# A change to a kernel

A Trainium2 kernel in Tile. Each change is traced through the code before it is run; then its result is given, and at the end why.

## The kernel

This version passes the check below. Parts that the changes do not touch are left out, as marked.

~~~python
from contextlib import ExitStack
from itertools import groupby
import concourse.bass as bass
import concourse.tile as tile
from concourse import mybir
from concourse._compat import with_exitstack
F32 = mybir.dt.float32
BF16 = mybir.dt.bfloat16
U8 = mybir.dt.uint8
U32 = mybir.dt.uint32
I32 = mybir.dt.int32
AF = mybir.ActivationFunctionType
ALU = mybir.AluOpType
AX = mybir.AxisListType
P = 128
B = 8
S = 128
D = 256
NC = D // P
T = B * S
# ... lines 21 to 27 left out
C_ID, C_LE, C_GT, C_CAUS, C_BO16, C_ONES = 0, 128, 256, 384, 512, 640
C_HM16, C_HM8, C_IOTA, C_COST, C_FREQ, C_NST = 768, 776, 792, 800, 808, 812
# ... lines 30 to 34 left out
def mm(nc, out, pairs):
    for i, (lhsT, rhs) in enumerate(pairs):
        nc.tensor.matmul(out, lhsT, rhs, start=(i == 0), stop=(i == len(pairs) - 1))
class Ctx:
    def __init__(self, nc, tc, a):
        self.nc, self.tc, self.a = nc, tc, a
        self.turn = 0
    def evac(self, out, in_):
        self.turn += 1
        if self.turn % 2:
            self.nc.scalar.copy(out, in_)
        else:
            self.nc.vector.tensor_copy(out, in_)
    def psum(self, shape, dtype, tag, bufs):
        if self.scores:
            tag, bufs = (tag, self.scores[tag]) if tag in self.scores else ("tr", self.scores["tr"])
        return self.ps.tile(list(shape), dtype, tag=tag, name=f"ps_{tag}", bufs=bufs)
    def mmt(self, shape=(P, 512), dtype=F32):
        return self.psum(shape, dtype, "mm", 4)
    def trt(self, shape=(P, 4, P), dtype=F32):
        return self.psum(shape, dtype, "tr", 2)
    def ot(self, shape=(P, D)):
        return self.psum(shape, F32, "o", 2)
    def pot(self):
        return self.psum((P, 4, P), F32, "po", 1)
    def banks(self, scores=None):
        self.bank.close()
        self.turn += 1
        self.scores = scores
        self.ps = self.bank.enter_context(
            self.tc.tile_pool(name=f"ps{self.turn}", bufs=2, space=bass.MemoryType.PSUM, reuse_waits="tile")
# ... lines 66 to 68 left out
    def weights(self, pack, rows=None):
        nc = self.nc
        w = self.wp.tile([P, W_COLS], F32, tag="w", name="w", bufs=2)
        if pack.shape[0] == P:
            nc.sync.dma_start(w[:, 0 : pack.shape[1]], pack)
        else:
            nc.sync.dma_start(w[:, 0 : pack.shape[0]], pack.partition_broadcast(P))
        if rows is not None:
            m = rows.shape[0]
            r = self.wp.tile([P, R_COLS], F32, tag="r", name="r", bufs=2)
            nc.sync.dma_start(r[:, 0:m], rows.partition_broadcast(P))
            return w, r
        return w
    def exp_table(self, keep=True):
        ins = self.nc.scalar.preload_act_table_set("natural_log_exp_and_others")
        if keep:
            self.tc.keep_in_program_order(ins)
    def rsqrt(self, out, x):
        nc = self.nc
        t = self.sm.tile(list(x.shape), F32, name="rs_t", bufs=4)
        nc.scalar.activation(t, x, AF.Ln)
        nc.scalar.activation(out, t, AF.Exp, scale=-0.5)
        nc.vector.tensor_tensor(t, out, out, ALU.mult)
        nc.vector.scalar_tensor_tensor(t, t, -0.5, x, ALU.mult, ALU.mult)
        nc.vector.scalar_tensor_tensor(out, t, 1.5, out, ALU.add, ALU.mult)
    def stream(self, pack):
        w = self.wp.tile([P, ST_COLS], F32, tag="st", name="st", bufs=2)
        self.nc.sync.dma_start(w[:, 0 : pack.shape[1]], pack)
        return w
    def norm(self, bias=None):
        nc, x = self.nc, self.x
        stats = self.sm.tile([P, B, 6], F32, name="ln_stats")
        mv = self.sm.tile([P, B, 2], F32, name="ln_mv")
        rstd = self.sm.tile([P, B], F32, name="ln_rstd")
        for b in range(B):
            nc.vector.bn_stats(stats[:, b, :], x[:, b, :])
            nc.vector.bn_aggr(mv[:, b, :], stats[:, b, :])
        var = self.sm.tile([P, B], F32, name="ln_var")
        nc.vector.tensor_scalar(var, mv[:, :, 1], 1e-05, None, ALU.add)
        self.exp_table()
        self.rsqrt(rstd, var)
        xn = self.xp.tile([P, B, D], F32, name="xn", bufs=1)
        xnT = self.xp.tile([P, NC, T], F32, name="xnT", bufs=1)
        for b in range(B):
            nc.vector.tensor_scalar(
                xn[:, b, :], x[:, b, :], mv[:, b, 0:1], rstd[:, b : b + 1], ALU.subtract, ALU.mult
            )
            if bias is not None:
                nc.gpsimd.tensor_tensor(x[:, b, :], x[:, b, :], bias, ALU.add)
        for g in range(2):
            for c in range(NC):
                pt = self.trt()
                for j in range(4):
                    nc.tensor.transpose(pt[:, j, :], xn[:, 4 * g + j, c * P : (c + 1) * P], self.ident)
                self.evac(xnT[:, c, g * 512 : (g + 1) * 512], pt.rearrange("p j t -> p (j t)"))
        return xn, xnT
    def add_x(self, b, y):
        self.nc.vector.tensor_tensor(self.x[:, b, :], y, self.x[:, b, :], ALU.add)
def tok(b):
    return slice(b * S, (b + 1) * S)
def scores(k, psc, q, kb):
    for r in range(4):
        rows = slice(32 * r, 32 * r + 32)
        rhs = kb[rows]
        n = rhs.shape[1] * rhs.shape[2]
        k.nc.tensor.matmul(psc(r, n), q[rows], rhs, start=True, stop=True)
# ... lines 135 to 138 left out
        pt = k.trt()
# ... lines 140 to 142 left out
def l0_attn(k):
# ... lines 144 to 148 left out
    _, xnT = k.norm(bp)
    H, HD = 16, 16
    with k.tc.tile_pool(name="l0a", bufs=2) as wk_:
        qT = wk_.tile([P, NC, T], F32, name="qT", bufs=1)
        kb = wk_.tile([P, NC, 2, T], F32, name="kb", bufs=1)
# ... lines 154 to 160 left out
        for g in range(2):
            ts_ = slice(g * 512, (g + 1) * 512)
            for o in range(NC):
                pm = k.mmt()
                mm(nc, pm, [(wq[:, c, o * P : (o + 1) * P], xnT[:, c, ts_]) for c in range(NC)])
                nc.scalar.activation(qT[:, o, ts_], pm, AF.Identity, bias=bq[:, o : o + 1])
                pm = k.mmt()
                mm(nc, pm, [(wk[:, c, o * P : (o + 1) * P], xnT[:, c, ts_]) for c in range(NC)])
                nc.scalar.activation(
                    kb[:, o, 0, ts_], pm, AF.Identity, bias=bkm[:, o, 0:1], scale=k.m16[:, 0:1]
# ... lines 171 to 174 left out
        for b in range(B):
            pv = k.ot()
            mm(nc, pv, [(xnT[:, c, tok(b)], wv[:, c, :]) for c in range(NC)])
            for o in range(NC):
                cs = slice(o * P, (o + 1) * P)
                nc.vector.tensor_tensor(
                    va[:, b, 2 * o : 2 * o + 2, :, 0:HD].rearrange("p j r d -> p r j d"),
                    pv[:, cs].rearrange("p (r j d) -> p r j d", r=4, d=HD),
                    bv[:, cs].rearrange("p (r j d) -> p r j d", r=4, d=HD),
                    ALU.add,
                )
        caus = k.c[:, C_CAUS : C_CAUS + P].unsqueeze(1).to_broadcast([P, H, P])
        k.banks({"tr": 2, "po": 1, "o": 1})
# ... lines 188 to 193 stand in the diff
            s = S_[b] = wk_.tile([P, 4, 4, P], F32, name="s", bufs=4)
            sv = s.rearrange("p r g t -> p (r g) t")
            nc.vector.tensor_tensor(sv, psc.rearrange("p r (g t) -> p (r g) t", t=P), caus, ALU.add)
        def less_max(b):
            sv = S_[b].rearrange("p r g t -> p (r g) t")
            mx = k.sm.tile([P, H], F32, name="mx")
            nc.vector.tensor_reduce(mx, sv, AX.X, ALU.max)
            nc.gpsimd.tensor_tensor(sv, sv, mx.unsqueeze(2).to_broadcast([P, H, P]), ALU.subtract)
        def values(b):
            po = PO[b] = k.pot()
            def use(g, pT):
# ... lines 205 to 209 left out
        def exp(b):
            sf = S_[b].rearrange("p r g t -> p (r g t)")
            nc.scalar.activation(sf, sf, AF.Exp, scale=HD**-0.5)
        def copied(b):
            OS[b] = back(k, wk_, PO[b])
        def turn(b):
            PB[b] = back_turned(k, OS[b])
        def divided(b):
            pb = PB[b].rearrange("p g (r e) -> p g r e", e=32)
            rec = k.sm.tile([P, 4, 4], F32, name="rec")
            nc.vector.reciprocal(rec, pb[:, :, :, HD])
# ... lines 221 to 229 left out
        def project(b):
            ov = OB[b].rearrange("p o r j d -> p (o r j d)").rearrange("p (t s) -> p s t", s=2)
            py = PY[b] = k.ot()
            mm(nc, py, [(ov[:, s_, :], wp[:, s_, :]) for s_ in range(2)])
        in_step(
            k, B,
            (3, copied), (3, turn), (0, score), (3, divided), (0, less_max),
# ... lines 237 to 249 left out
def all_turned(k, wk_, src, copies):
    out = []
    for g in range(4):
        pt = k.trt()
        for r in range(4):
            k.nc.tensor.transpose(pt[:, r, :], src(g)[:, r, :], k.ident)
        out.append(wk_.tile([P, 4, P], F32, name="pT", bufs=5))
# ... lines 257 to 267 left out
def in_step(k, n, *stages):
    with k.tc.manual_schedule():
        for t in range(n + max(lag for lag, _ in stages)):
            for lag, f in stages:
                if 0 <= t - lag < n:
                    f(t - lag)
def l0_xattn(k):
# ... lines 275 to 279 left out
    _, xnT = k.norm(r[:, 0:256])
    H, HD = 32, 8
    with k.tc.tile_pool(name="l0x", bufs=2) as wk_, ExitStack() as inner:
        pr = inner.enter_context(k.tc.tile_pool(name="l0xp", bufs=2))
# ... lines 284 to 301 left out
        qT = wk_.tile([P, NC, T], F32, name="qT", bufs=1)
# ... lines 303 to 357 left out
        wk_ = inner.enter_context(k.tc.tile_pool(name="l0xa", bufs=2, reuse_waits="tile"))
        k.banks({"tr": 3, "po": 1})
        SC, PT = {}, {}
        S_, PO, OS, PB, OB, OT, PY = {}, {}, {}, {}, {}, {}, {}
# ... lines 362 to 374 left out
        def score(u):
# ... lines 376 to 388 left out
        def turn_p(u):
# ... lines 390 to 405 left out
        def last(f):
            return lambda u: f(u // NC) if u % NC else None
        def copied(b):
            OS[b] = back(k, wk_, PO[b])
        def turn(b):
            PB[b] = back_turned(k, OS[b])
# ... lines 412 to 439 left out
def l0_ffn(k):
# ... lines 441 to 444 left out
    with k.tc.tile_pool(name="l0f", bufs=2) as wk_:
# ... lines 446 to 461 left out
        wg, wv = (wb[:, m, :].rearrange("p (c n) -> p c n", c=NC) for m in range(2))
        wo = wb[:, 2, :].rearrange("p (c n) -> p c n", c=8)
        for _ in range(4):
            next(pieces)
        x = k.x
        stats = k.sm.tile([P, B, 6], F32, name="ln_stats")
        mv = k.sm.tile([P, B, 2], F32, name="ln_mv")
        rstd = k.sm.tile([P, B], F32, name="ln_rstd")
# ... lines 470 to 474 left out
        xn = k.xp.tile([P, B, D], F32, name="xn", bufs=1)
# ... lines 476 to 484 left out
        nc.vector.tensor_reduce(gx, xn, AX.X, ALU.max, apply_absolute_value=True)
# ... lines 486 to 502 left out
        for b in range(B):
# ... lines 504 to 533 left out
            py = k.ot()
            mm(nc, py, [(hT[:, c, :], wo[:, c, :]) for c in range(8)])
            nc.vector.scalar_tensor_tensor(x[:, b, :], py, gh, x[:, b, :], ALU.mult, ALU.add)
def l1_attn(k):
# ... lines 538 to 541 left out
    H, HD = 16, 16
    with k.tc.tile_pool(name="l1a", bufs=2) as wk_:
# ... lines 544 to 551 left out
        _, xnT = k.norm()
        G = 4
        for b0 in range(0, B, G):
# ... lines 555 to 590 left out
            for i in range(G):
                zT = wk_.tile([P, NC, P], F32, name="zT")
                turned(k, z[:, i, :], lambda g0, m: zT, NC)
                py = k.ot()
                mm(nc, py, [(zT[:, c, :], wof[:, c, :]) for c in range(NC)])
                k.add_x(b0 + i, py)
def folds(k, pool):
# ... lines 598 to 613 left out
    for name, to, wv_at, wo_at, kv in (("p4", k.wvo1, 1536, 2048, KV_ALL), ("p10", k.wvo3, 1280, 1536, KV_HALF)):
        n = max(kv) + 1
        for hg in range(4):
# ... lines 617 to 621 left out
            for g in range(2):
# ... lines 623 to 626 left out
                at = 4 * hg + 2 * g
# ... lines 628 to 641 left out
class Heads:
    def __init__(self, k, wk_, wvo):
        self.k, self.wk, self.wvo = k, wk_, wvo
        self.p, self.pT, self.uT, self.po = {}, {}, {}, {}
    def bank(self, tag, shape=(P, 4, P), bufs=1):
        return self.k.ps.tile(list(shape), F32, tag=tag, name="ps_" + tag, bufs=bufs)
    def sbuf(self, name, bufs=1):
        return self.wk.tile([P, 4, P], F32, name=name, bufs=bufs)
    def turn_p(self, u):
        k = self.k
        pt = self.bank("tr", bufs=2)
        p = self.p.pop(u)
        for j in range(4):
            k.nc.tensor.transpose(pt[:, j, :], p[:, j, :], k.ident)
        self.pT[u] = self.sbuf("pT")
        k.nc.scalar.copy(self.pT[u], pt)
    def mix(self, u):
        k = self.k
        pu = self.bank("u")
        mm(k.nc, pu, [(k.cx[:, u // 4, :], self.pT.pop(u))])
        self.uT[u] = self.sbuf("uT", 2)
        k.nc.scalar.copy(self.uT[u], pu)
    def output(self, u):
        k = self.k
        b, hg = divmod(u, 4)
        if hg == 0:
            self.po[b] = self.bank("o", (P, D), 2)
        uT = self.uT.pop(u)
# ... lines 670 to 673 left out
        if hg == 3:
            k.add_x(b, self.po.pop(b))
def l1_xattn(k):
    nc, a = k.nc, k.a
    HD = 128
# ... lines 679 to 681 left out
    nc.vector.tensor_tensor(gqk, g2[:, 0:1], g2[:, 1:2], ALU.mult)
    with (
        k.tc.tile_pool(name="l1x", bufs=2, reuse_waits="tile") as wk_,
        k.tc.tile_pool(name="l1xw", bufs=1, reuse_waits="tile") as wp,
    ):
        wvo = wp.tile([P, 16, D], F32, name="wvo")
        wkk = wp.tile([P, 4, 512], F32, name="wkk")
        wq = wp.tile([P, 4, NC, 512], F32, name="wq")
        for hg in range(4):
            nc.sync.dma_start(wq[:, hg].rearrange("p c n -> p (c n)"), a["p4"][hg][:, 0:1024])
        for hg in range(4):
# ... lines 693 to 698 stand in the diff
        Q, K, R, QN, KN, QT, KT, SC = ({} for _ in range(8))
        def queries(u):
            b, hg = divmod(u, 4)
            Q[u] = h.bank("q")
            mm(nc, Q[u], [(xnT[:, c, tok(b)], wq[:, hg, c, :]) for c in range(NC)])
        def keys(u):
            b, hg = divmod(u, 4)
            K[u] = h.bank("k")
            mm(nc, K[u], [(k.ctxT[:, b, :], wkk[:, hg, :])])
        def squares(u, of, n):
            if n == 0:
                R[u] = k.sm.tile([P, 2, 4], F32, name="rqk", bufs=3)
            sq = h.sbuf("sq", 2)
            nc.scalar.activation(sq, of[u], AF.Square)
            nc.vector.tensor_reduce(R[u][:, n, :], sq, AX.X, ALU.add)
        def norms(u):
            x = R.pop(u).rearrange("p n j -> p (n j)")
            nc.vector.tensor_scalar(x, x, 1.0 / HD, 1e-05, ALU.mult, ALU.add)
            r = k.sm.tile([P, 2, 4], F32, name="rqk1")
            k.rsqrt(r.rearrange("p n j -> p (n j)"), x)
            for n, (src, dst, name) in enumerate(((Q, QN, "qn"), (K, KN, "kn"))):
                dst[u] = h.sbuf(name)
                nc.vector.tensor_tensor(
                    dst[u], src.pop(u), r[:, n, :].unsqueeze(2).to_broadcast([P, 4, P]), ALU.mult
                )
        def turn(u, src, dst, name):
            pt = h.bank("tr", bufs=2)
            t = src.pop(u)
            for j in range(4):
                nc.tensor.transpose(pt[:, j, :], t[:, j, :], k.ident)
            dst[u] = h.sbuf(name)
            if src is QN:
                nc.scalar.copy(dst[u], pt)
            else:
                nc.scalar.activation(dst[u], pt, AF.Copy, scale=gqk)
        def score(u):
            SC[u] = h.bank("sc")
            for j in range(4):
                mm(nc, SC[u][:, j, :], [(QT[u][:, j, :], KT[u][:, j, :])])
            del QT[u], KT[u]
        def soften(u):
            psc = SC.pop(u)
            mx = k.sm.tile([P, 4], F32, name="mx")
            nc.vector.tensor_reduce(mx, psc, AX.X, ALU.max)
            s = h.p[u] = h.sbuf("s", 3)
            nc.vector.tensor_tensor(s, psc, mx.unsqueeze(2).to_broadcast([P, 4, P]), ALU.subtract)
            nc.scalar.activation(s, s, AF.Exp, scale=HD**-0.5)
            sums = k.sm.tile([P, 4], F32, name="sums")
# ... lines 747 to 757 stand in the diff
    top = k.sm.tile([P, B, 8], F32, name="top")
    idx = k.sm.tile([P, B, 8], U32, name="idx")
    idf = k.sm.tile([P, B, 8], F32, name="idf")
    for b in range(B):
        nc.vector.max(top[:, b, :], probs[:, b, :])
        nc.vector.max_index(idx[:, b, :], top[:, b, :], probs[:, b, :])
    nc.vector.tensor_copy(idf, idx)
    iota = k.c[:, C_IOTA : C_IOTA + 8].unsqueeze(1).to_broadcast([P, B, 8])
    hots = []
    for n in range(2):
        hot = k.sm.tile([P, B, 8], F32, name=f"hot{n}")
        nc.vector.tensor_tensor(hot, iota, idf[:, :, n].unsqueeze(2).to_broadcast([P, B, 8]), ALU.is_equal)
        hots.append(hot)
    return top, hots
def softmax_small(k, lg, probs):
    nc = k.nc
    n = lg.shape[2]
    mx = k.sm.tile([P, B], F32, name="gmx")
    nc.vector.tensor_reduce(mx, lg, AX.X, ALU.max)
    nc.vector.tensor_tensor(lg, lg, mx.unsqueeze(2).to_broadcast([P, B, n]), ALU.subtract)
    nc.scalar.activation(lg, lg, AF.Exp)
    nc.vector.tensor_reduce(mx, lg, AX.X, ALU.add)
    nc.vector.reciprocal(mx, mx)
    nc.vector.tensor_tensor(probs, lg, mx.unsqueeze(2).to_broadcast([P, B, n]), ALU.mult)
# ... lines 782 to 787 stand in the diff
        w = k.moe.tile([P, MOE_COLS], F32, name=f"moe{n}", bufs=1)
        for e in range(EXPERTS):
# ... lines 790 to 863 stand in the diff
    w1, w3 = k.moe_w or moe_weights(k)
    with k.tc.tile_pool(name="l1f", bufs=2, reuse_waits="tile") as wk_:
# ... lines 866 to 906 stand in the diff
        def up(i):
            at = WH[i] = nc.tensor.value_load(whose[0:1, i : i + 1], min_val=0, max_val=(E - 1) * 1024)
            xT = XT.pop(i)
            p1 = bank("h1", (P, I), 2)
            mm(nc, p1, [(xT[:, c, :], w1[:, bass.ds(at + c * I, I)]) for c in range(NC)])
            sl = wk_.tile([P, I], F32, name="sl")
            nc.scalar.activation(sl, p1, AF.Silu)
            p3 = bank("h3", (P, I), 2)
            mm(nc, p3, [(xT[:, c, :], w3[:, bass.ds(at + c * I, I)]) for c in range(NC)])
            H[i] = wk_.tile([P, 4, P], F32, name="h")
            nc.vector.tensor_tensor(H[i].rearrange("p c t -> p (c t)"), p3, sl, ALU.mult)
        def turn(i):
            pt = bank("t", (P, 4, P))
            h = H.pop(i)
            for c in range(4):
                nc.tensor.transpose(pt[:, c, :], h[:, c, :], k.ident)
            HT[i] = wk_.tile([P, 4, P], F32, name="hT")
            nc.scalar.copy(HT[i], pt)
        def down(i):
            at = WH.pop(i)
# ... lines 927 to 948 stand in the diff
    wqkv = w[:, 0:1536].rearrange("p (c n) -> p c n", c=NC)
    wo = w[:, 1536:2048].rearrange("p (c n) -> p c n", c=NC)
    dp = w[:, 2048:2050]
    _, xnT = k.norm()
    with k.tc.tile_pool(name="l2a", bufs=2) as wk_:
        dec = k.sm.tile([P, 2], F32, name="dec")
        nc.scalar.activation(dec, dp, AF.Exp, scale=-1.0)
        nc.vector.tensor_scalar(dec, dec, 1.0, None, ALU.add)
        nc.vector.reciprocal(dec, dec)
        dt_ = wk_.tile([P, NC, B, S], F32, name="dect", bufs=1)
        nst = k.c[:, C_NST : C_NST + S].unsqueeze(1).to_broadcast([P, B, S])
        for o in range(NC):
            nc.vector.tensor_scalar(dt_[:, o, :, :], nst, dec[:, o : o + 1], None, ALU.mult)
        qT = wk_.tile([P, NC, T], F32, name="qT", bufs=1)
        kT = wk_.tile([P, NC, T], F32, name="kT", bufs=1)
        kvT = wk_.tile([P, NC, T], F32, name="kvT", bufs=1)
        for o in range(NC):
            for g in range(2):
                ts_ = slice(g * 512, (g + 1) * 512)
                for n, dst in ((0, qT), (1, kT), (2, kvT)):
                    pm = k.mmt()
                    cs = slice(n * D + o * P, n * D + (o + 1) * P)
                    mm(nc, pm, [(wqkv[:, c, cs], xnT[:, c, ts_]) for c in range(NC)])
                    if n < 2:
                        t = wk_.tile([P, 512], F32, name="t")
                        nc.vector.tensor_scalar(t, pm, 0.0, None, ALU.min)
                        nc.scalar.activation(t, t, AF.Exp)
                        nc.vector.scalar_tensor_tensor(dst[:, o, ts_], pm, 0.0, t, ALU.max, ALU.add)
                    else:
                        nc.vector.tensor_tensor(dst[:, o, ts_], pm, kT[:, o, ts_], ALU.mult)
            rkv = wk_.tile([P, T], F32, name="rkv")
            rks = wk_.tile([P, T], F32, name="rks")
            dd = dt_[:, o, :, :].rearrange("p b s -> p (b s)")
            nc.vector.tensor_tensor_scan(rkv, dd, kvT[:, o, :], 0.0, ALU.mult, ALU.add)
            nc.vector.tensor_tensor_scan(rks, dd, kT[:, o, :], 0.0, ALU.mult, ALU.add)
            nc.gpsimd.tensor_tensor(rks, rks, qT[:, o, :], ALU.mult)
            nc.gpsimd.tensor_tensor(rkv, rkv, qT[:, o, :], ALU.mult)
            for g in range(2):
                ts_ = slice(g * 512, (g + 1) * 512)
                pd = k.mmt()
# ... lines 989 to 993 left out
        for b in range(B):
            py = k.ot()
            mm(nc, py, [(qT[:, c, tok(b)], wo[:, c, :]) for c in range(NC)])
            k.add_x(b, py)
def l2_xattn(k):
# ... lines 999 to 1006 left out
    _, xnT = k.norm(bo)
    H, HD, G = 16, 16, 4
    with k.tc.tile_pool(name="l2x", bufs=2) as wk_, ExitStack() as inner:
        pr = inner.enter_context(k.tc.tile_pool(name="l2xp", bufs=2))
# ... lines 1011 to 1031 left out
        qT = wk_.tile([P, NC, T], F32, name="qT", bufs=1)
# ... lines 1033 to 1073 left out
        wk_ = inner.enter_context(k.tc.tile_pool(name="l2xa", bufs=2, reuse_waits="tile"))
        parts = ((0, SM), (SM, S))
        k.banks({"tr": 2, "po": 2})
        SC, PT = {}, {}
        S_, PO, OS, OB, OT, PY = {}, {}, {}, {}, {}, {}
        act, dve = nc.scalar.copy, nc.vector.tensor_copy
        def score(b):
# ... lines 1081 to 1097 left out
        def turn_p(b):
# ... lines 1099 to 1143 left out
def l2_ffn(k):
    nc, a = k.nc, k.a
    E, R = 6, 16
# ... lines 1147 to 1154 left out
    _, xnT = k.norm(bb)
    pl = k.ot((P, B, E))
    for b in range(B):
        mm(nc, pl[:, b, :], [(xnT[:, c, tok(b)], wr[:, c, :]) for c in range(NC)])
    lg = k.sm.tile([P, B, E], F32, name="lg6")
    nc.vector.tensor_tensor(lg, pl, br.unsqueeze(1).to_broadcast([P, B, E]), ALU.add)
    probs = k.sm.tile([P, B, 8], F32, name="probs")
    nc.vector.memset(probs, -1.0)
    softmax_small(k, lg, probs[:, :, 0:E])
    _, hots = top2(k, probs)
# ... lines 1165 to 1168 left out
    with k.tc.tile_pool(name="l2f", bufs=2) as wk_:
        for b in range(B):
# ... lines 1171 to 1183 left out
            py = k.ot()
            mm(nc, py, [(xnT[:, c, tok(b)], wb[:, c, :]) for c in range(NC)] + [(hT, wB)])
            k.add_x(b, py)
def l3_attn(k):
    nc, a = k.nc, k.a
    H, HD, DI = 64, 64, 4096
    parts = k.tc.dram_tile([3, H, B, S], BF16, name="parts")
    K = 3 + 3 * 2 * B
    with (
        k.tc.tile_pool(name="l3a", bufs=1, reuse_waits="tile") as wk_,
        k.tc.tile_pool(name="l3aw", bufs=1, reuse_waits="tile") as wp,
    ):
        def tile_(shape, name, bufs=1, pool=wk_):
            return pool.tile([P, *shape], F32, name=name, bufs=bufs)
        XZ, WO = {}, {}
        def load(p):
            XZ[p] = tile_([2, NC, 2 * P], "wxz", 3, wp)
            WO[p] = tile_([2, D], "wo", 4, wp)
            st = a["p9s"][p // 2]
            at = p % 2 * 2 * P
# ... lines 1204 to 1220 left out
        _, xnT = k.norm()
        le = k.c[:, C_LE : C_LE + P]
# ... lines 1223 to 1235 left out
        def bank(tag, bufs=2):
            return k.ps.tile([P, 512], F32, tag=tag, name="ps_" + tag, bufs=bufs)
# ... lines 1238 to 1259 left out
        def sums(n):
# ... lines 1261 to 1264 left out
        def decay(n, i):
# ... lines 1266 to 1271 left out
            at = 2 * n + h
# ... lines 1273 to 1275 left out
        def exp(n, h):
            at = 2 * n + h
# ... lines 1278 to 1293 left out
        PY = {}
        def scan(n):
            dtx, ee = DTX.pop(n), EE.pop(n)
            for g in range(2):
                py = PY[n, g] = bank("ty")
# ... lines 1299 to 1305 left out
            YG[n] = tile_([T], "yg", 4)
# ... lines 1307 to 1312 left out
        def gate(n, g):
# ... lines 1314 to 1317 left out
            at = slice(n % 2 * P, n % 2 * P + P)
# ... lines 1319 to 1335 left out
        def output(some, b):
# ... lines 1337 to 1341 left out
        with k.tc.manual_schedule():
            ze, ul = (tile_([2, B, H], "yg", 4) for _ in range(2))
# ... lines 1344 to 1374 left out
            rest = ul.rearrange("p i b h -> p (i b h)")[:, 0:512].rearrange("p (i s) -> p i s", s=S)
# ... lines 1376 to 1486 left out
            pr = bank("ty")
# ... lines 1488 to 1498 left out
def l3_xattn(k):
    nc = k.nc
    HD = 128
    wk_ = k.l3x
# ... lines 1503 to 1507 left out
    _, xnT = k.norm()
    k.banks()
    h = Heads(k, wk_, wvo)
    TT, SC, SUM = {}, {}, {}
    def queries(u):
# ... lines 1513 to 1518 left out
    def score(u):
# ... lines 1520 to 1529 left out
    def soften(u):
        s = h.p[u]
        nc.scalar.activation(s, s, AF.Exp, scale=HD**-0.5)
        sums = k.sm.tile([P, 4], F32, name="sums")
# ... lines 1534 to 1541 left out
def l3_ffn(k):
# ... lines 1543 to 1545 left out
    up = w[:, 256:512]
    sw1, sw2 = w[:, 512:640], w[:, 640:768]
    core = w[:, 768:1280].rearrange("p (c n) -> p c n", c=NC)
# ... lines 1549 to 1557 left out
    _, xnT = k.norm()
# ... lines 1559 to 1561 left out
    pl = k.ot((P, B, 8))
# ... lines 1563 to 1566 left out
    lg = k.sm.tile([P, B, 8], F32, name="lg")
    nc.vector.tensor_tensor(lg, pl, lb.unsqueeze(1).to_broadcast([P, B, 8]), ALU.add)
    probs = k.sm.tile([P, B, 8], F32, name="probs")
    softmax_small(k, lg, probs)
    top, hots = top2(k, probs)
# ... lines 1572 to 1583 left out
    rest = k.sm.tile([P, B, 8], F32, name="rest")
# ... lines 1585 to 1587 left out
    with k.tc.tile_pool(name="l3f", bufs=2) as wk_:
# ... lines 1589 to 1599 left out
        zero = wk_.tile([8, P], F32, name="zero", bufs=1)
# ... lines 1601 to 1630 left out
        for e, hid in enumerate(HID):
            n = hid // P
            for h in range(2):
# ... lines 1634 to 1639 left out
                for i in range(4):
                    b = 4 * h + i
                    py = k.ot((P, P))
# ... lines 1643 to 1647 left out
        for b in range(B):
            pt = k.trt((P, P))
            nc.tensor.transpose(pt, acc[:, b, :], k.ident)
            oT = wk_.tile([P, P], F32, name="oT")
            k.evac(oT, pt)
            py = k.ot()
            mm(nc, py, [(gx[:, c, tok(b)], core[:, c, :]) for c in range(NC)] + [(oT, up)])
            k.add_x(b, py)
LAYERS = [
    l0_attn, l0_xattn, l0_ffn,
# ... lines 1658 to 1662 left out
def decoder(ctx: ExitStack, tc: tile.TileContext, a, out):
    nc = tc.nc
    k = Ctx(nc, tc, a)
    const = ctx.enter_context(tc.tile_pool(name="const", bufs=1))
    k.xp = ctx.enter_context(tc.tile_pool(name="xp", bufs=1))
    k.sm = ctx.enter_context(tc.tile_pool(name="sm", bufs=2))
    k.c = const.tile([P, C_N], F32, name="consts")
    nc.sync.dma_start(k.c, a["consts"])
    k.x = const.tile([P, B, D], F32, name="x")
    for g in range(2):
        nc.scalar.dma_start(k.x[:, 4 * g : 4 * g + 4, :], a["x"][4 * g : 4 * g + 4].rearrange("b s d -> s b d"))
    k.ident = k.c[:, C_ID : C_ID + P]
    k.ones = k.c[:, C_ONES : C_ONES + P]
    k.ident_b = const.tile([P, P], BF16, name="ident_b")
    nc.vector.tensor_copy(k.ident_b, k.ident)
    small = const.tile([P, 3], F32, name="small")
    for i, value in enumerate((1e-05, 1e-06, 1.5707963267948966)):
        nc.gpsimd.memset(small[:, i : i + 1], value)
    k.eps5, k.eps6, k.half_pi = (small[:, i : i + 1] for i in range(3))
    masks = const.tile([P, 6], F32, name="masks")
    k.m16, k.m8 = masks[:, 0:2], masks[:, 2:6]
    for m, at in ((k.m16, C_HM16), (k.m8, C_HM8)):
        n = m.shape[1]
        nc.vector.tensor_reduce(m, k.c[:, at : at + 4 * n].rearrange("p (r j) -> p j r", j=n), AX.X, ALU.add)
    k.bank = ctx.enter_context(ExitStack())
    k.banks()
    k.ctxT = const.tile([P, B, S], F32, name="ctxT")
# ... lines 1690 to 1699 stand in the diff
    with tc.tile_pool(name="start", bufs=1) as start:
        rows = start.tile([2 * B, 2 * B, S], BF16, name="less_own_rows")
        nc.gpsimd.tensor_scalar(
# ... lines 1703 to 1711 stand in the diff
    k.wqk3 = tc.dram_tile([P, NC, 16, P], F32, name="wqk3")
    with tc.tile_pool(name="mask", bufs=1) as start:
        mu = start.tile([P, B, S], U8, name="mu")
        nc.gpsimd.dma_start(
            mu.rearrange("p b s -> p (b s)"), a["mask_BxS2_bf1"].rearrange("b s -> (b s)").partition_broadcast(P)
        )
        nc.vector.tensor_copy(k.mb, mu)
        nc.vector.tensor_reduce(k.anyk, k.mb, AX.X, ALU.max)
        nc.vector.tensor_scalar(k.mb, k.mb, 1.0, -NEG, ALU.subtract, ALU.mult)
    if l0_ffn not in LAYERS:
        with tc.tile_pool(name="folds", bufs=2) as pool:
            for _ in folds(k, pool):
                pass
    homes = {l1_xattn: "moe", l1_ffn: "moe", l3_attn: None, l3_xattn: "wp2", l3_ffn: "wp2"}
    homes.update({f: "wp1" for f in (l2_attn, l2_xattn, l2_ffn)})
    for home, some in groupby(LAYERS, lambda f: homes.get(f, "wp0")):
        with ExitStack() as pools:
            if home == "wp2":
                k.l3x = pools.enter_context(tc.tile_pool(name="l3x", bufs=2, reuse_waits="tile"))
            if home:
                bufs = 1 if home == "moe" else 2
                pool = pools.enter_context(tc.tile_pool(name=home, bufs=bufs, reuse_waits="tile"))
                if home == "moe":
                    k.moe, k.moe_w = pool, None
# ... lines 1736 to 1742 left out
def _arrays(i):
    import numpy as np
    f32 = np.float32
    def rows(m):
        n = m.shape[0] // P
        return m.reshape(n, P, -1).transpose(1, 0, 2).reshape(P, -1)
    def pack(*parts):
        return np.ascontiguousarray(np.concatenate(parts, 1))
    def below(m):
        return np.concatenate([m, np.zeros((P - m.shape[0], m.shape[1]), m.dtype)])
    def cols(v):
        return v.reshape(-1, P).T
    a = {n: i[n] for n in ("x", "ctx_1024", "fside_BxSx2_0")}
    a["mask_BxS2_bf1"] = np.ascontiguousarray(i["mask_BxS2_bf1"]).view(np.uint8)
    at = np.arange(P)
# ... lines 1758 to 1867 left out
    ex = range(8)
# ... lines 1869 to 1892 left out
~~~

## The check

Each version is built for the chip and then run in the instruction-level simulator with its race detector on. The run must end, and the outputs must be finite and agree with the reference within bounds. A version can fail by a data race, a semaphore race, a deadlock, NaN or inf, wrong values, a read of memory that it has not written, or a refusal by the build. The simulator fills memory that was never written with NaN and refuses most reads of bytes that still belong to an earlier tile. Tile gives a tile its slot at its first write; tiles of one tag take their slots in the order in which the code first writes them, while other ready work may be reordered; a deadlock over slots is found when the kernel is built.

## Change 1, to the kernel above

~~~diff
--- before.py
+++ after.py
@@ -188,6 +188,8 @@
         S_, PO, OS, PB, OB, PY = {}, {}, {}, {}, {}, {}
         act = nc.scalar.copy
         def score(b):
+            if b == 2:
+                clear_rows(k)
             psc = k.sct()
             for o in range(NC):
                 scores(k, lambda r, n: psc[:, r, o * 256 : o * 256 + n], qT[:, o, tok(b)], kb[:, o, :, tok(b)])
@@ -693,6 +695,7 @@
             nc.sync.dma_start(wkk[:, hg, :], a["p4"][hg][:, 1024:1536])
         nc.sync.dma_start(wvo, k.wvo1)
         k.moe_w = moe_weights(k)
+        k.route = route = Route(k, lambda: h.bank("o", (P, 512), 2))
         _, xnT = k.norm()
         k.banks()
         h = Heads(k, wk_, wvo)
@@ -747,11 +750,16 @@
             nc.vector.tensor_reduce(sums, s, AX.X, ALU.add)
             nc.vector.reciprocal(sums, sums)
             nc.gpsimd.tensor_tensor(s, s, sums.unsqueeze(2).to_broadcast([P, 4, P]), ALU.mult)
+        def last(f):
+            return lambda u: f(u // 4) if u % 4 == 3 else None
         in_step(
             k, 4 * B,
-            (0, queries), (2, soften), (0, lambda u: squares(u, Q, 0)), (3, h.turn_p), (0, keys),
-            (0, lambda u: squares(u, K, 1)), (1, lambda u: turn(u, QN, QT, "qT")), (0, norms),
-            (1, lambda u: turn(u, KN, KT, "kT")), (3, h.mix), (4, h.output), (1, score),
+            (5, last(route.stats)), (6, last(route.logits)), (7, last(route.rank)),
+            (0, queries), (2, soften), (0, lambda u: squares(u, Q, 0)), (7, last(route.send)),
+            (3, h.turn_p), (0, keys), (6, last(route.caps)),
+            (0, lambda u: squares(u, K, 1)), (1, lambda u: turn(u, QN, QT, "qT")), (5, last(route.rows)), (0, norms),
+            (1, lambda u: turn(u, KN, KT, "kT")), (6, last(route.choose)), (3, h.mix), (5, last(route.turn)),
+            (4, h.output), (1, score),
         )
 def top2(k, probs):
     nc = k.nc
@@ -782,6 +790,12 @@
 EXPERTS, CHOICES = 8, 2
 BLOCKS = (CHOICES * T + EXPERTS * (P - 1)) // P
 MOE_COLS = EXPERTS * 1024
+ROW = D + 2
+def clear_rows(k):
+    n = k.rows_in.shape[0] // P
+    k.nc.gpsimd.dma_start(
+        k.rows_in.rearrange("(n p) d -> p n d", p=P), k.zero_rows.unsqueeze(1).to_broadcast([P, n, ROW])
+    )
 def moe_weights(k):
     ws = []
     for n in range(2):
@@ -790,74 +804,158 @@
             k.nc.sync.dma_start(w[:, e * 1024 : (e + 1) * 1024], k.a["p5"][e][:, n * 1024 : (n + 1) * 1024])
         ws.append(w)
     return ws
-def places(k, pool, hots):
-    nc = k.nc
-    E = EXPERTS
-    def small(name, shape, dtype=F32):
-        return pool.tile([P, *shape], dtype, name=name, bufs=1)
-    m = small("m_to", (B, E))
-    nc.vector.tensor_tensor(m, hots[0], hots[1], ALU.add)
-    before = small("m_before", (B + 1, E))
-    nc.vector.memset(before[:, 0, :], 0.0)
-    for b in range(B):
-        nc.vector.tensor_tensor(before[:, b + 1, :], before[:, b, :], m[:, b, :], ALU.add)
-    pr = k.ot((P, B * E + E))
-    mm(
-        nc, pr[:, 0 : B * E],
-        [
-            (k.c[:, C_LE : C_LE + P], m.rearrange("p b e -> p (b e)")),
-            (k.ones, before[:, 0:B, :].rearrange("p b e -> p (b e)")),
-        ],
-    )
-    mm(nc, pr[:, B * E :], [(k.ones, before[:, B, :])])
-    iota = k.c[:, C_IOTA : C_IOTA + 8]
-    full = small("m_full", (8,))
-    nc.vector.tensor_scalar(full, iota, float(P), None, ALU.mult)
-    more = small("m_more", (E, 8))
-    nc.vector.tensor_tensor(
-        more,
-        pr[:, B * E :].unsqueeze(2).to_broadcast([P, E, 8]),
-        full.unsqueeze(1).to_broadcast([P, E, 8]),
-        ALU.is_gt,
-    )
-    n = small("m_n", (E,))
-    nc.vector.tensor_reduce(n, more, AX.X, ALU.add)
-    ends = small("m_ends", (E,))
-    ones = k.ones[:, 0:E]
-    nc.vector.tensor_tensor_scan(ends, ones, n, 0.0, ALU.mult, ALU.add)
-    first = small("m_first", (E,))
-    nc.vector.tensor_tensor(first, ends, n, ALU.subtract)
-    nc.vector.tensor_scalar(first, first, float(P), -1.0, ALU.mult, ALU.add)
-    at = small("m_at", (B, E))
-    nc.vector.tensor_tensor(
-        at,
-        pr[:, 0 : B * E].rearrange("p (b e) -> p b e", e=E),
-        first.unsqueeze(1).to_broadcast([P, B, E]),
-        ALU.add,
-    )
-    place = small("m_place", (CHOICES, B))
-    for c in range(CHOICES):
-        t = small(f"m_t{c}", (B, E))
-        nc.vector.tensor_tensor(t, at, hots[c], ALU.mult)
-        nc.vector.tensor_reduce(place[:, c, :], t, AX.X, ALU.add)
-    idx = small("m_idx", (CHOICES, B), U32)
-    nc.vector.tensor_copy(idx, place)
-    count = small("m_count", (BLOCKS,))
-    nc.vector.tensor_tensor_scan(
-        count, k.ones[:, 0:BLOCKS], k.ones[:, 0:BLOCKS], -1.0, ALU.mult, ALU.add
-    )
-    past = small("m_past", (BLOCKS, E))
-    nc.vector.tensor_tensor(
-        past,
-        count.unsqueeze(2).to_broadcast([P, BLOCKS, E]),
-        ends.unsqueeze(1).to_broadcast([P, BLOCKS, E]),
-        ALU.is_ge,
-    )
-    nc.vector.tensor_reduce(count, past, AX.X, ALU.add)
-    nc.vector.tensor_scalar(count, count, float(E - 1), 1024.0, ALU.min, ALU.mult)
-    whose = small("m_whose", (BLOCKS,), I32)
-    nc.vector.tensor_copy(whose, count)
-    return idx, whose
+class Route:
+    def __init__(self, k, bank):
+        nc, E = k.nc, EXPERTS
+        self.k, self.bank = k, bank
+        self.sent = []
+        self.wg = self.tile("wgate", [NC, E])
+        nc.sync.dma_start(self.wg, k.a["p5g"].rearrange("p (c n) -> p c n", c=NC))
+        self.le, self.all = (self.tile(n, [P], BF16) for n in ("le_b", "ones_b"))
+        nc.gpsimd.tensor_copy(self.le, k.c[:, C_LE : C_LE + P])
+        nc.gpsimd.tensor_copy(self.all, k.ones)
+        self.before = self.tile("before", [B + 1, E], BF16)
+        nc.gpsimd.memset(self.before[:, 0, :], 0.0)
+        at = self.tile("at", [2])
+        nc.vector.tensor_reduce(at[:, 0:1], k.c[:, C_GT : C_GT + P], AX.X, ALU.add)
+        nc.vector.tensor_scalar(at[:, 0:1], at[:, 0:1], 2.0, 1.0, ALU.mult, ALU.add)
+        nc.vector.tensor_scalar(at[:, 1:2], at[:, 0:1], 1.0, None, ALU.add)
+        self.at = at
+        self.first = self.tile("e_first", [8])
+        nc.vector.tensor_scalar(self.first, k.c[:, C_IOTA : C_IOTA + 8], float(T), -1.0, ALU.mult, ALU.add)
+        self.v = {}
+    def tile(self, name, shape, dtype=F32, bufs=1):
+        return self.k.moe.tile([P, *shape], dtype, name="rt_" + name, bufs=bufs)
+    def stats(self, b):
+        k, nc = self.k, self.k.nc
+        st, mv, var = self.tile("st", [6]), self.tile("mv", [2], bufs=2), self.tile("var", [1], bufs=2)
+        nc.vector.bn_stats(st, k.x[:, b, :])
+        nc.vector.bn_aggr(mv, st)
+        nc.vector.tensor_scalar(var, mv[:, 1:2], 1e-05, None, ALU.add)
+        rstd = self.tile("rstd", [1], bufs=2)
+        self.v[b] = mv, rstd
+        k.rsqrt(rstd, var)
+    def rows(self, b):
+        mv, rstd = self.v[b]
+        k, nc = self.k, self.k.nc
+        xr = self.tile("xr", [CHOICES, ROW], bufs=2)
+        nc.vector.tensor_scalar(xr[:, 0, 0:D], k.x[:, b, :], mv[:, 0:1], rstd, ALU.subtract, ALU.mult)
+        for c in range(CHOICES):
+            nc.gpsimd.tensor_scalar(xr[:, c, D + 1 :], self.at[:, c : c + 1], float(2 * b * S), None, ALU.add)
+        self.v[b] = xr
+    def turn(self, b):
+        k, nc, xr = self.k, self.k.nc, self.v[b]
+        nc.gpsimd.tensor_copy(xr[:, 1, 0:D], xr[:, 0, 0:D])
+        bank = self.bank()
+        pt = bank[:, 0:D].rearrange("p (c t) -> p c t", c=NC)
+        for c in range(NC):
+            nc.tensor.transpose(pt[:, c, :], xr[:, 0, c * P : (c + 1) * P], k.ident)
+        xT = self.tile("xT", [NC, P])
+        nc.scalar.copy(xT, pt)
+        self.v[b] = xr, xT, bank
+    def logits(self, b):
+        k, nc = self.k, self.k.nc
+        xr, xT, bank = self.v[b]
+        pl = bank[:, D : D + 8]
+        mm(nc, pl, [(xT[:, c, :], self.wg[:, c, :]) for c in range(NC)])
+        ex = self.tile("ex", [8])
+        nc.scalar.activation(ex, pl, AF.Exp, scale=1.0 / 15.0)
+        self.v[b] = xr, bank, pl, ex
+    def caps(self, b):
+        nc = self.k.nc
+        xr, bank, pl, cap = self.v[b]
+        top = self.tile("top", [8])
+        nc.vector.tensor_scalar(cap, cap, 1.0, None, ALU.add)
+        nc.vector.reciprocal(cap, cap)
+        nc.vector.tensor_scalar(cap, cap, -60.0, 30.0, ALU.mult, ALU.add)
+        nc.vector.max(top, cap)
+        nc.vector.tensor_scalar(cap, cap, top[:, 0:1], None, ALU.subtract)
+        sums = self.tile("sums", [1])
+        nc.scalar.activation(cap, cap, AF.Exp, accum_out=sums)
+        self.v[b] = xr, bank, cap, sums
+    def choose(self, b):
+        k, nc = self.k, self.k.nc
+        xr, bank, e, sums = self.v[b]
+        nc.vector.reciprocal(sums, sums)
+        nc.vector.tensor_scalar(e, e, sums, None, ALU.mult)
+        top, idx, idf = self.tile("top", [8]), self.tile("idx", [8], U32), self.tile("idf", [8])
+        nc.vector.max(top, e)
+        nc.vector.max_index(idx, top, e)
+        nc.vector.tensor_copy(idf, idx)
+        iota = k.c[:, C_IOTA : C_IOTA + 8]
+        hots = self.tile("hots", [CHOICES, 8])
+        for c in range(CHOICES):
+            nc.vector.tensor_scalar(hots[:, c, :], iota, idf[:, c : c + 1], None, ALU.is_equal)
+        m = self.tile("m", [8], BF16)
+        nc.vector.tensor_tensor(m, hots[:, 0, :], hots[:, 1, :], ALU.add)
+        nc.vector.tensor_tensor(self.before[:, b + 1, :], self.before[:, b, :], m, ALU.add)
+        nc.vector.tensor_copy(xr[:, :, D], top[:, 0:CHOICES])
+        self.v[b] = xr, bank, hots, m
+    def rank(self, b):
+        nc = self.k.nc
+        xr, bank, hots, m = self.v[b]
+        pr = bank[:, D + 8 : D + 16]
+        mm(nc, pr, [(self.le, m), (self.all, self.before[:, b, :])])
+        if b == B - 1:
+            self.total = bank[:, D + 16 : D + 24]
+            mm(nc, self.total, [(self.all, self.before[:, B, :])])
+        at, place, idx = self.tile("place_of", [8]), self.tile("place", [CHOICES]), self.tile("to", [CHOICES], U32, 2)
+        t = self.tile("t", [CHOICES, 8])
+        nc.vector.tensor_tensor(at, pr, self.first, ALU.add)
+        nc.vector.tensor_tensor(t, hots, at.unsqueeze(1).to_broadcast([P, CHOICES, 8]), ALU.mult)
+        nc.vector.tensor_reduce(place, t, AX.X, ALU.add)
+        nc.vector.tensor_copy(idx, place)
+        self.v[b] = xr, idx
+    def send(self, b):
+        k = self.k
+        xr, idx = self.v.pop(b)
+        for c in range(CHOICES):
+            ins = k.nc.gpsimd.indirect_dma_start(
+                out=k.rows_in,
+                out_offset=bass.IndirectOffsetOnAxis(ap=idx[:, c : c + 1], axis=0),
+                in_=xr[:, c, :],
+                in_offset=None,
+            )
+            for other in self.sent:
+                k.tc.declare_no_dep(ins.ins, other.ins, reason="rows go to different places")
+            self.sent.append(ins)
+    def blocks(self):
+        k, nc, E = self.k, self.k.nc, EXPERTS
+        iota = k.c[:, C_IOTA : C_IOTA + 8]
+        full = self.tile("full", [8])
+        nc.vector.tensor_scalar(full, iota, float(P), None, ALU.mult)
+        n_of = self.tile("n_of", [E])
+        nc.vector.tensor_copy(n_of, self.total)
+        more = self.tile("more", [E, 8])
+        nc.vector.tensor_tensor(
+            more, n_of.unsqueeze(2).to_broadcast([P, E, 8]), full.unsqueeze(1).to_broadcast([P, E, 8]), ALU.is_gt
+        )
+        n = self.tile("n", [E])
+        nc.vector.tensor_reduce(n, more, AX.X, ALU.add)
+        ends = self.tile("ends", [E])
+        nc.vector.tensor_tensor_scan(ends, k.ones[:, 0:E], n, 0.0, ALU.mult, ALU.add)
+        number = self.tile("number", [BLOCKS])
+        nc.vector.tensor_tensor_scan(
+            number, k.ones[:, 0:BLOCKS], k.ones[:, 0:BLOCKS], -1.0, ALU.mult, ALU.add
+        )
+        past = self.tile("past", [BLOCKS, E])
+        of_blocks = ends.unsqueeze(1).to_broadcast([P, BLOCKS, E])
+        nc.vector.tensor_tensor(past, number.unsqueeze(2).to_broadcast([P, BLOCKS, E]), of_blocks, ALU.is_ge)
+        count, start = self.tile("count", [BLOCKS]), self.tile("begin", [BLOCKS])
+        nc.vector.tensor_reduce(count, past, AX.X, ALU.add)
+        nc.vector.tensor_tensor(past, past, of_blocks, ALU.mult)
+        nc.vector.tensor_reduce(start, past, AX.X, ALU.max)
+        nc.vector.tensor_tensor(start, number, start, ALU.subtract)
+        nc.vector.scalar_tensor_tensor(start, count, float(T // P), start, ALU.mult, ALU.add)
+        nc.vector.tensor_scalar(start, start, float(E * T // P), float(P), ALU.min, ALU.mult)
+        p = self.tile("p", [1])
+        nc.vector.tensor_reduce(p, k.c[:, C_GT : C_GT + P], AX.X, ALU.add)
+        nc.vector.tensor_scalar(start, start, p, None, ALU.add)
+        take, whose = self.tile("take", [BLOCKS], U32), self.tile("whose", [BLOCKS], I32)
+        nc.vector.tensor_copy(take, start)
+        nc.vector.tensor_scalar(count, count, float(E - 1), 1024.0, ALU.min, ALU.mult)
+        nc.vector.tensor_copy(whose, count)
+        return take, whose
 def l1_ffn(k):
     nc, a = k.nc, k.a
     E, I = EXPERTS, 512
@@ -866,41 +964,29 @@
         w2 = wk_.tile([P, MOE_COLS], F32, name="moe2", bufs=1)
         for e in range(E):
             nc.sync.dma_start(w2[:, e * 1024 : (e + 1) * 1024], a["p5"][e][:, 2048:3072])
-        wg = k.sm.tile([P, NC, 8], F32, name="wgate")
-        nc.sync.dma_start(wg, a["p5g"].rearrange("p (c n) -> p c n", c=NC))
-        xn, xnT = k.norm()
-        pl = k.ot((P, B, 8))
-        for b in range(B):
-            mm(nc, pl[:, b, :], [(xnT[:, c, tok(b)], wg[:, c, :]) for c in range(NC)])
-        lg = k.sm.tile([P, B, 8], F32, name="lg")
-        nc.scalar.activation(lg, pl, AF.Tanh, scale=1.0 / 30.0)
-        nc.vector.tensor_scalar(lg, lg, 30.0, None, ALU.mult)
-        probs = k.sm.tile([P, B, 8], F32, name="probs")
-        softmax_small(k, lg, probs)
-        top, hots = top2(k, probs)
-        idx, whose = places(k, wk_, hots)
-        sent = []
-        for c in range(CHOICES):
+        if k.route is None:
+            k.route = r = Route(k, lambda: k.mmt())
+            k.exp_table()
             for b in range(B):
-                ins = nc.gpsimd.indirect_dma_start(
-                    out=k.rows_in,
-                    out_offset=bass.IndirectOffsetOnAxis(ap=idx[:, c, b : b + 1], axis=0),
-                    in_=xn[:, b, :],
-                    in_offset=None,
-                )
-                for other in sent:
-                    k.tc.declare_no_dep(ins.ins, other.ins, reason="rows go to different places")
-                sent.append(ins)
+                for stage in (r.stats, r.rows, r.turn, r.logits, r.caps, r.choose, r.rank, r.send):
+                    stage(b)
+        take, whose = k.route.blocks()
         k.banks()
-        XT, H, HT = {}, {}, {}
+        XS, XT, H, HT, sent = {}, {}, {}, {}, []
         def bank(tag, shape, bufs=1):
             return k.ps.tile(list(shape), F32, tag=tag, name="ps_" + tag, bufs=bufs)
         def fetch(i):
-            xs = wk_.tile([P, D], F32, name="xs", bufs=4)
-            nc.sync.dma_start(xs, k.rows_in[i * P : (i + 1) * P, :])
+            xs = XS[i] = wk_.tile([P, ROW], F32, name="xs", bufs=6)
+            nc.gpsimd.indirect_dma_start(
+                out=xs,
+                out_offset=None,
+                in_=k.rows_in,
+                in_offset=bass.IndirectOffsetOnAxis(ap=take[:, i : i + 1], axis=0),
+            )
+        def turn_x(i):
             pt = bank("x", (P, NC, P))
             for c in range(NC):
-                nc.tensor.transpose(pt[:, c, :], xs[:, c * P : (c + 1) * P], k.ident)
+                nc.tensor.transpose(pt[:, c, :], XS[i][:, c * P : (c + 1) * P], k.ident)
             XT[i] = wk_.tile([P, NC, P], F32, name="xT")
             nc.vector.tensor_copy(XT[i], pt)
         WH = {}
@@ -927,22 +1013,28 @@
             hT = HT.pop(i)
             py = bank("y", (P, D))
             mm(nc, py, [(hT[:, c, :], w2[:, bass.ds(at + c * D, D)]) for c in range(4)])
-            y = wk_.tile([P, D], F32, name="y")
-            nc.vector.tensor_copy(y, py)
-            nc.sync.dma_start(k.rows_out[i * P : (i + 1) * P, :], y)
-        in_step(k, BLOCKS, (2, turn), (1, up), (0, fetch), (2, down))
+            xs = XS.pop(i)
+            to = wk_.tile([P, 1], U32, name="to")
+            nc.vector.tensor_copy(to, xs[:, D + 1 : D + 2])
+            y = wk_.tile([P, D], F32, name="y", bufs=3)
+            nc.vector.tensor_scalar(y, py, xs[:, D : D + 1], None, ALU.mult)
+            ins = nc.gpsimd.indirect_dma_start(
+                out=k.rows_out,
+                out_offset=bass.IndirectOffsetOnAxis(ap=to[:, 0:1], axis=0),
+                in_=y,
+                in_offset=None,
+            )
+            for other in sent:
+                k.tc.declare_no_dep(ins.ins, other.ins, reason="places differ, but for the first, which none reads")
+            sent.append(ins)
+        in_step(k, BLOCKS, (3, turn), (2, up), (0, fetch), (1, turn_x), (3, down))
         for b in range(B):
+            y2 = wk_.tile([P, CHOICES, D], F32, name="y2", bufs=8)
+            (nc.sync, nc.scalar)[b % 2].dma_start(
+                y2, k.rows_out[1 + CHOICES * b * S : 1 + CHOICES * (b + 1) * S, :].rearrange("(p c) d -> p c d", c=CHOICES)
+            )
             for c in range(CHOICES):
-                yg = wk_.tile([P, D], F32, name="yg", bufs=8)
-                nc.gpsimd.indirect_dma_start(
-                    out=yg,
-                    out_offset=None,
-                    in_=k.rows_out,
-                    in_offset=bass.IndirectOffsetOnAxis(ap=idx[:, c, b : b + 1], axis=0),
-                )
-                nc.vector.scalar_tensor_tensor(
-                    k.x[:, b, :], yg, top[:, b, c : c + 1], k.x[:, b, :], ALU.mult, ALU.add
-                )
+                k.add_x(b, y2[:, c, :])
 def l2_attn(k):
     nc, a = k.nc, k.a
     w = k.weights(a["p6"])
@@ -1690,10 +1782,13 @@
     k.cx = const.tile([P, B, P], F32, name="cx")
     nc.scalar.dma_start(k.cx, a["ctx_1024"].rearrange("b s d -> s b d"))
     turned(k, k.cx.rearrange("p b d -> p (b d)"), lambda g, m: k.ctxT[:, g : g + m, :], B)
-    k.rows_in = tc.dram_tile([BLOCKS * P, D], F32, name="rows_in")
-    k.rows_out = tc.dram_tile([BLOCKS * P, D], F32, name="rows_out")
-    zero = const.tile([P, D], F32, name="zero_rows")
-    nc.gpsimd.memset(zero, 0.0)
+    k.rows_in = tc.dram_tile([EXPERTS * T + P, ROW], F32, name="rows_in")
+    k.rows_out = tc.dram_tile([1 + CHOICES * T, D], F32, name="rows_out")
+    k.zero_rows = const.tile([P, ROW], F32, name="zero_rows")
+    nc.gpsimd.memset(k.zero_rows, 0.0)
+    k.route = None
+    if l0_attn not in LAYERS:
+        clear_rows(k)
     k.zero_b = const.tile([P, P], BF16, name="zero_b")
     nc.gpsimd.memset(k.zero_b, 0.0)
     k.less_own = tc.dram_tile([2 * B, 2 * B, S], BF16, name="less_own")
@@ -1703,9 +1798,6 @@
             rows, k.c[0 : 2 * B, C_ID : C_ID + 2 * B].unsqueeze(2).to_broadcast([2 * B, 2 * B, S]), -1.0, None, ALU.mult
         )
         nc.gpsimd.dma_start(k.less_own, rows)
-    nc.gpsimd.dma_start(
-        k.rows_in.rearrange("(n p) d -> p n d", p=P), zero.unsqueeze(1).to_broadcast([P, BLOCKS, D])
-    )
     k.mb = const.tile([P, B, S], F32, name="mb")
     k.anyk = const.tile([P, B], F32, name="anyk")
     k.wvo1, k.wvo3 = (tc.dram_tile([P, 16, D], F32, name=n) for n in ("wvo1", "wvo3"))
~~~

### Trace

1. Hunks in order.
- `score` in `l0_attn`: `clear_rows(k)` at b == 2, a GpSimd DMA zeroing `rows_in`.
- `l1_xattn`: builds `Route` (pool `moe`, PSUM tag "o") before `norm`; eight route stages join `in_step` at lags 5, 6, 7.
- `ROW = 258`, `clear_rows`.
- `places` becomes `Route`: per-batch gating, bf16 `le`, `all`, `m`, `before`, scatter into `rows_in`, `blocks`.
- `l1_ffn`: gather by `take`, scale by column D, scatter by column D+1 into `rows_out`, plain reload `y2`.
- `decoder`: `rows_in` [8320, 258], `rows_out` [2049, 256]; old clear removed.

2. Stage timing. `last(f)` fires at u = 4b+3. `h.output` (lag 4) adds into `x[:, b]` at t = 4b+7. At t = 4b+8 come `stats`, `rows`, `turn` in list order; at 4b+9 `logits`, `caps`, `choose`; at 4b+10 `rank`, `send`. The tuples in `self.v[b]` match at each hand-over. The lambda's `h` is first looked up in `turn`, after `h = Heads(...)`.

3. Does tag "o" (bufs 2) deadlock? First writes: po[0] at t=4, last read t=7. At t=8 the list has `route.turn` before `h.output`: bank(0), then po[1]. bank(0) takes the free slot, po[1] takes po[0]'s. bank(0) is last read by `rank` at t=10, po[1] at t=11. At t=12 bank(1) and po[2] find both released by earlier instructions. For b=7: bank(7) at t=36, no po[8]; the loop runs to t=38. No wait points forward in program order.

4. PSUM count in `l1_xattn`: q, k, sc, u one bank each, tr 2, o 2: 8. The (P, 512) fp32 tile is 2 KiB, one bank, so the tag does not grow.

5. `self.total` is a slice of bank(7), from the pool open in `l1_xattn`. It is read by `nc.vector.tensor_copy(n_of, self.total)` in `blocks`, called in `l1_ffn` before its `k.banks()`. The removed code used `k.ot` at the same spot, so a pool is open there. Whether the layer loop (lines 1736 to 1742) calls `k.banks()` between layers is left out. The printed lines show no close between write and read, and no further "o" tile.

6. Written-bits in the route bank. The Trainium skill, "PSUM — Partial Sum Buffer", states that a first matmul clears the bits of the whole bank but keeps the data. Columns: transposes 0:256, `pl` 256:264, `pr` 264:272, `total` 272:280. Each `mm` group runs start to stop consecutively on TensorE with no other group of that bank in between; `total`'s start clears bits after `pr` is complete, and `pr`'s data survives for the VectorE read. ScalarE and VectorE accesses to the bank are within one tile, which Tile serializes.

7. Gating. 30·tanh(z/30) = 30 − 60/(e^(z/15)+1): `Exp` scale 1/15, add 1, reciprocal, `-60.0, 30.0`. It matches. `max` gives the largest in `top[:, 0:1]`; exp with `accum_out=sums`, then normalise. `Exp` and `Ln` share the set that `norm` loaded; `Tanh` is gone. `top` (bufs 1) is allocated in `caps` and again in `choose`; the first is last read within `caps`. `xr[:, :, D]` gets `top[:, 0:2]`, the weights the old code multiplied by.

8. bf16 exactness. `before[p, b, e]` counts per partition up to 8; `m`, `le`, `all` are 0 or 1. Both matmul operands are bf16 and PSUM sums in fp32. `before[:, 0]` is set by the memset, `before[:, b+1]` by `choose(b)`, ahead of `rank(b)` and of `total`.

9. Places. `first = e·1024 − 1`; `pr` is the inclusive rank, 1 to at most 1024, as in the old code, which also subtracted 1. Row = e·1024 + rank − 1 ≤ 8191, unique. `at` takes p as the row sum of the `C_GT` block; its definition is left out. With that sum equal to p, `at` = 2p+1+c, plus 256b: b=0 gives 1 to 256, b=7 gives 1793 to 2048, within 2049 rows. `y2` reads rows 1+256b onward as `(p c)`: row 1+256b+2p+c, the same index.

10. `xr` coverage: [0, 0:D] by `rows`, [1, 0:D] by `turn`, column 257 by `rows`, column 256 by `choose`; all 258 columns are written before `send`. With bufs 2, xr(b+1) at t = 4b+12 needs only xr(b−1) released.

11. `blocks`. BLOCKS = (2048 + 1016)//128 = 23. Take n = 3,2,2,2,2,2,2,2: ends = 3,5,…,17. Block 0: count 0, start 0, row 0. Block 4: count 1, largest passed end 3, 8+1 = 9, row 1152, expert 1's second block. Block 17: count 8, 64+0, row 8192. Block 22: 69 clamps to 64, row 8192+p ≤ 8319. In bounds, and rows 8192 onward hold zeros from `clear_rows`.

12. Padding rows carry weight 0 and place 0, so `y` = 0·finite goes to row 0. Many partitions and many DMAs write row 0. The Trainium skill, "DMA: Bandwidth & Descriptors", warns that a destination index repeated in one scatter leaves one writer's data; all writers carry zero and `y2` starts at row 1, so values hold. The race question remains: the scatters of different blocks are unordered by `declare_no_dep(..., reason="places differ, but for the first, which none reads")`. `y` has bufs 3, so up to three scatters can be in flight. In the example of step 11, blocks 17 to 22 each write row 0 128 times. With 23 blocks for 2048 rows, 896 padding rows exist on every input. No semaphore orders scatter i+1 behind scatter i: the same page says that sharing a queue does not order two DMAs. In the old code the undeclared scatters went to distinct rows, so this overlap is new. These are two unordered writes to the same 1 KiB of DRAM. The Trainium skill does not say whether the detector honours the declaration; the declaration is made to the scheduler, on whole instruction pairs, and covered whole-tensor destinations before.

13. Other DRAM edges. `send` against `clear_rows`, `fetch` against `send`, and `y2` against the scatters keep their tracked dependencies on the DRAM tiles. Rows 1 to 2048 are each written once. `clear_rows` moves 65 rows of 1032 bytes per partition; k = 16 engines each see 520 descriptors against 184 before. Whether that fits the GpSimd ring is not determined by the printed lines.

14. Slots and space. `xs` is written at t=i and freed after `down` at i+3: four live of six. Route tiles add about 4.1 KiB (`xr`), 1 KiB (`xT`) and small tiles to `moe`; `zero_rows` grows 8 bytes. The `l1_xattn` total cannot be formed, as the constant sizes are left out.

15. Weighing. Arithmetic, slots and banks close. The one printed hazard is the unordered writes to row 0 of `rows_out`. Against it stands the explicit `declare_no_dep` on exactly those pairs, the same device under which the passing scatters already overlapped on a whole-tensor destination, and no reader of row 0. Lesser risks are `self.total` across layers and SBUF space. The forecast is a narrow pass, with a data race on row 0 the likeliest failure.

Verdict before the run: it passes the check (chance of passing: 52 in 100).

### Result

The version failed with a data race.

~~~text
RaceCondition: Single-core race (core 0)
WRITE(rows_out_99) without proper synchronization with prior op WRITE(rows_out_99) that updates DMASW1_49 to 80, but this WRITE only waited on DMASW1_49 >= 64. Both are SDMA packets (numbered per (queue, engine) ring, over the whole run, in the order their producers registered them): prior is packets on SWDGE queue 0 (qPoolDynamic) engines 8,9,10,11,12,13,14,15 (#33 on engine 0); current is packet #35 on SWDGE queue 0 (qPoolDynamic) engine 15: one is a single packet on engine 15 and the other is sprayed over several engines, of which that one is not known to move, alone, the bytes both touch,  [cut]
Prior Instruction I-6692 :  PL DMACopy wait:S[DVE_49]>=1205 out=[dt.float32@rows_out_99_set:[[256, 2049], [1, 256]]] in=[dt.float32@y_6688_set:[[256, 128], [1, 256]], dt.uint32@to_6686_set:[[1, 128], [1, 1]], R[Pool_last_index_6690]] queue=qPoolDynamic mode=Copy oob_is_err=True cce_op=AluOpType.bypass single_packet=False ant_dge_precooked=False  update:S[DMASW1_49]+=16
Current Instruction I-6739 :  PL DMACopy wait:S[DVE_49]>=1209 out=[dt.float32@rows_out_99_set:[[256, 2049], [1, 256]]] in=[dt.float32@y_6735_set:[[256, 128], [1, 256]], dt.uint32@to_6733_set:[[1, 128], [1, 1]], R[Pool_last_index_6737]] queue=qPoolDynamic mode=Copy oob_is_err=True cce_op=AluOpType.bypass single_packet=False ant_dge_precooked=False  update:S[DMASW3_49]+=16
~~~

## Trying a fix

Step 12 found it: scatter I-6692 (`y_6688`, updating DMASW1_49 to 80) and scatter I-6739 (`y_6735`, waiting only for >= 64) both write row 0 of `rows_out`. The message is cut. Each padding row needs its own destination; distinct clear values would repeat where blocks clamp to row 8192.

~~~diff
--- before.py
+++ after.py
@@ -956,5 +956,8 @@
         nc.vector.tensor_scalar(count, count, float(E - 1), 1024.0, ALU.min, ALU.mult)
         nc.vector.tensor_copy(whose, count)
-        return take, whose
+        spare = self.tile("spare", [BLOCKS])
+        nc.vector.tensor_scalar(spare, number, float(P), float(1 + CHOICES * T), ALU.mult, ALU.add)
+        nc.vector.tensor_scalar(spare, spare, p, None, ALU.add)
+        return take, whose, spare
 def l1_ffn(k):
     nc, a = k.nc, k.a
@@ -971,5 +974,5 @@
                 for stage in (r.stats, r.rows, r.turn, r.logits, r.caps, r.choose, r.rank, r.send):
                     stage(b)
-        take, whose = k.route.blocks()
+        take, whose, spare = k.route.blocks()
         k.banks()
         XS, XT, H, HT, sent = {}, {}, {}, {}, []
@@ -1016,5 +1019,10 @@
             xs = XS.pop(i)
             to = wk_.tile([P, 1], U32, name="to")
-            nc.vector.tensor_copy(to, xs[:, D + 1 : D + 2])
+            place = wk_.tile([P, 1], F32, name="place")
+            nc.vector.tensor_scalar(place, xs[:, D + 1 : D + 2], 0.0, None, ALU.is_equal)
+            nc.vector.scalar_tensor_tensor(
+                place, place, spare[:, i : i + 1], xs[:, D + 1 : D + 2], ALU.mult, ALU.add
+            )
+            nc.vector.tensor_copy(to, place)
             y = wk_.tile([P, D], F32, name="y", bufs=3)
             nc.vector.tensor_scalar(y, py, xs[:, D : D + 1], None, ALU.mult)
@@ -1026,5 +1034,5 @@
             )
             for other in sent:
-                k.tc.declare_no_dep(ins.ins, other.ins, reason="places differ, but for the first, which none reads")
+                k.tc.declare_no_dep(ins.ins, other.ins, reason="rows go to different places")
             sent.append(ins)
         in_step(k, BLOCKS, (3, turn), (2, up), (0, fetch), (1, turn_x), (3, down))
@@ -1784,5 +1792,5 @@
     turned(k, k.cx.rearrange("p b d -> p (b d)"), lambda g, m: k.ctxT[:, g : g + m, :], B)
     k.rows_in = tc.dram_tile([EXPERTS * T + P, ROW], F32, name="rows_in")
-    k.rows_out = tc.dram_tile([1 + CHOICES * T, D], F32, name="rows_out")
+    k.rows_out = tc.dram_tile([1 + CHOICES * T + BLOCKS * P, D], F32, name="rows_out")
     k.zero_rows = const.tile([P, ROW], F32, name="zero_rows")
     nc.gpsimd.memset(k.zero_rows, 0.0)
~~~

Block i sends the padding row of partition p to 2049 + 128i + p, at most 4992 of 4993 rows; real rows keep 1 to 2048. No two scatters then share a row, so the declaration holds. `spare` adds 92 bytes and `place` two four-byte slots before padding. `number` and `p` stay live. A hidden fault in the reloads or a later layer, or a tight SBUF total, is the remaining risk, and it looks small. Chance of passing: 85 in 100.

The patched version passed the check.

The run confirms the cause and the patch, though not on a chip. The patch cures the fault: rows no longer coincide, so the scatters can still overlap. It gives up DRAM space and two more VectorE instructions per block; row 0 is now unused. "Each padding row needs its own destination" is too strong for the reported race, since completion waits between scatters also order them. The forecast's formula rests on the left-out `C_GT` values.

## Why change 1 failed

`declare_no_dep` drops the write-after-write wait but excuses nothing: two DMA writes of the same bytes, with no drain or barrier between them, still need a completion wait. The rule comes from the check's message. The old scatters had the same declaration and were protected by their distinct rows, as those of `send` are. By the code only the checker objects to the shared row, because `y2` reads from row 1 (not run on a chip).

The trace in hindsight. Step 12 found the fault: "These are two unordered writes to the same 1 KiB of DRAM." Step 15 named the race as the likeliest failure, but set against it "the same device under which the passing scatters already overlapped on a whole-tensor destination". The forecast of a pass assumed that the detector honours `declare_no_dep`, or that an unread row is excused. The old scatters shared a tensor but no row, so they tested neither assumption. The printed reason admits the overlap ("but for the first"), and the check lists a data race as a failure, with no exception for bytes that nothing reads.

Step 12 has two slips. The old scatters were declared, not "undeclared". `to` takes the pool's `bufs=2`, so at most two scatters are in flight, not three; two suffice.

The lesser risks of step 15 did not strike. The build found space, the failing run reached the scatters of `down`, which come after the read of `self.total` in `blocks`, and the patched version passed.

To carry over. Where `declare_no_dep` covers indirect scatters, work out the destination index of every row, padding included. If two of the DMAs share an index and no other completion wait orders them (here the two slots of `to` order scatter i+2 behind scatter i, but nothing orders i+1), they are unordered writes to the same bytes and the check reports a race, even when nothing reads that row.
